# A change to a kernel

A Trainium2 kernel in Tile for eight cores. Each change is traced through the code before it is run; then its result is given, and at the end why.

## The inputs

From the reference program:

~~~python
kernel_name = 'mk_decoder_postln_d1_seqx_r8_4365b9'
~~~

The reference program's inputs, by name, type and shape, before any split over the cores:

~~~text
x: bfloat16 [8, 128, 128]
ctx_1024: bfloat16 [8, 77, 128]
L0_attn_w_qkv: bfloat16 [128, 3072]
L0_attn_w_conv: bfloat16 [16, 1, 13, 1]
L0_attn_w_fc: bfloat16 [1024, 128]
L0_attn_b_fc: bfloat16 [128]
L0_ffn_gate_w: bfloat16 [128, 8]
L0_ffn_w1: bfloat16 [8, 128, 512]
L0_ffn_b1: bfloat16 [8, 512]
L0_ffn_w2: bfloat16 [8, 512, 128]
L0_ffn_b2: bfloat16 [8, 128]
~~~

## The kernel

This version passes the check below.

~~~python
from concourse import mybir
import concourse.bass as bass
from concourse.libnrt import PhysicalAddress
from concourse.replica_groups import get_dma_mask_from_physical, logical_to_physical_core_id
F32 = mybir.dt.float32
F32R = mybir.dt.float32r
BF = mybir.dt.bfloat16
U32 = mybir.dt.uint32
ALU = mybir.AluOpType
ACTF = mybir.ActivationFunctionType
AX = mybir.AxisListType
PSUM = bass.MemoryType.PSUM
ET = mybir.EngineType
def input_shard_spec():
    ax = ("core_a", "core_b", "hbm")
    return {"x": (ax, None, None), "ctx_1024": (ax, None, None)}
def kernel(tc, ins, outs):
    nc = tc.nc
    with tc.tile_pool(name="sb", bufs=1) as sb, tc.tile_pool(name="pv", bufs=1, space=PSUM) as pvp, tc.tile_pool(
        name="ps", bufs=1, space=PSUM
    ) as psp:
        with tc.manual_schedule(engines={ET.PE, ET.DVE, ET.Activation, ET.Pool, ET.SP}):
            body(tc, nc, ins, outs, sb, pvp, psp)
def body(tc, nc, ins, outs, sb, pvp, psp):
    x = ins["x"].rearrange("o t d -> (o t) d")
    ctx = ins["ctx_1024"].rearrange("o t d -> (o t) d")
    wqkv = ins["L0_attn_w_qkv"]
    wconv = ins["L0_attn_w_conv"].rearrange("h a k b -> h (a k b)")
    wfc = ins["L0_attn_w_fc"]
    bfc = ins["L0_attn_b_fc"]
    gate = ins["L0_ffn_gate_w"]
    w1 = ins["L0_ffn_w1"]
    b1 = ins["L0_ffn_b1"]
    w2 = ins["L0_ffn_w2"]
    b2 = ins["L0_ffn_b2"]
    out = outs[0]
    V, S, G, T, Y = nc.vector, nc.scalar, nc.gpsimd, nc.tensor, nc.sync
    def st(shape, dt, name):
        return sb.tile(shape, dt, name=name)
    def ps(shape, name, slot):
        return psp.tile(shape, F32, name=name, tag=slot)
    def q32(k):
        return slice(32 * k, 32 * k + 32)
    def bc4(t):
        return t[:].rearrange("p (o j) -> p o j", o=1).to_broadcast([128, 4, 32])
    def free(later, earlier):
        tc.declare_no_dep(later.ins, earlier.ins, reason="both only read PSUM")
    def row3(ap):
        return ap.rearrange("p (n o) -> p n o", o=1)
    def last_bc(ap, n, k):
        return ap.rearrange("p (n o) -> p n o", o=1).to_broadcast([128, n, k])
    x_sb = st([128, 128], BF, "x_sb")
    Y.dma_start(out=x_sb[:], in_=x[:, :])
    wq = st([128, 1024], BF, "wq")
    S.dma_start(out=wq[:], in_=wqkv[:, 0:1024])
    wc_sb = st([16, 13], BF, "wc_sb")
    Y.dma_start(out=wc_sb[:], in_=wconv[:, :])
    wk = st([128, 1024], BF, "wk")
    Y.dma_start(out=wk[:], in_=wqkv[:, 1024:2048])
    wv = st([128, 1024], BF, "wv")
    Y.dma_start(out=wv[:], in_=wqkv[:, 2048:3072])
    wfc_sb = st([128, 8, 128], BF, "wfc_sb")
    Y.dma_start(out=wfc_sb[:], in_=wfc.rearrange("(c p) o -> p c o", p=128))
    ctx_sb = st([77, 128], BF, "ctx_sb")
    Y.dma_start(out=ctx_sb[:], in_=ctx[:, :])
    bfc_sb = st([128, 1], BF, "bfc_sb")
    Y.dma_start(out=bfc_sb[:], in_=bfc.rearrange("(d o) -> d o", o=1))
    gate_sb = st([128, 8], BF, "gate_sb")
    Y.dma_start(out=gate_sb[:], in_=gate[:, :])
    b1_sb = st([128, 8, 128], BF, "b1_sb")
    b2_sb = st([128, 8, 128], BF, "b2_sb")
    eye3 = st([128, 288], BF, "eye3")
    klBD = st([128, 8, 2, 32], F32, "klBD")
    qlBD = st([128, 8, 128], F32R, "qlBD")
    uBD = st([128, 8, 128], F32R, "uBD")
    wtile = st([128, 512], BF, "wtile")
    V.memset(wtile[:], 0.0)
    def fill(p, *cols):
        for n in cols:
            T.matmul(p[:, 0:n], lhsT=wtile[:, 0:128], rhs=wtile[:, 0:n], start=True, stop=True)
    def warm(name, slot, *cols):
        fill(ps([128, 512], name, slot), *cols)
    G.memset(eye3[:], 0.0)
    G.affine_select(out=eye3[:, 0:128], in_=eye3[:, 0:128], compare_op=ALU.not_equal, fill=1.0, base=0,
                    pattern=[[-1, 128]], channel_multiplier=1)
    G.affine_select(out=eye3[:, 160:288], in_=eye3[:, 160:288], compare_op=ALU.not_equal, fill=1.0, base=-127,
                    pattern=[[1, 128]], channel_multiplier=1)
    V.memset(klBD[:], 0.0)
    V.reduce_max(out=eye3[:, 128:160], in_=eye3[:, 0:128].rearrange("p (m l) -> p m l", l=4), axis=AX.X)
    V.memset(qlBD[:].bitcast(F32), 0.0)
    idf = st([128, 128], F32, "idf")
    V.tensor_copy(idf[:], eye3[:, 0:128])
    iq = st([128, 32], F32, "iq")
    iq35 = st([128, 32], F32, "iq35")
    iq6 = st([128, 32], F32, "iq6")
    iq275 = st([128, 32], F32, "iq275")
    i35, i6875, i275 = bc4(iq35), bc4(iq6), bc4(iq275)
    bones = st([128, 4, 32], F32, "bones")
    qsum = st([128, 4], F32, "qsum")
    aTI = st([128, 4, 64], F32, "aTI")
    onesf = st([1, 128], F32, "onesf")
    def small_consts():
        V.reduce_sum(out=qsum[:], in_=idf[:].rearrange("p (a b) -> p a b", a=4), axis=AX.X)
        V.reduce_sum(out=iq[:], in_=idf[:].rearrange("p (a b) -> p b a", a=4), axis=AX.X)
        V.tensor_scalar(iq35[:], iq[:], -3.5, None, ALU.mult)
        V.tensor_scalar(iq6[:], iq[:], 0.6875, None, ALU.mult)
        V.tensor_scalar(iq275[:], iq[:], 2.75, None, ALU.mult)
        V.tensor_copy(aTI[:, :, 32:64], bc4(iq))
        V.memset(onesf[:], 1.0)
    G.memset(uBD[:].bitcast(F32), 0.0)
    zero = st([128, 1024], BF, "zero")
    G.memset(zero[:].bitcast(F32), 0.0)
    G.memset(b1_sb[:].bitcast(F32), 0.0)
    G.memset(b2_sb[:].bitcast(F32), 0.0)
    mhalf = st([128, 1], F32, "mhalf")
    G.memset(mhalf[:], -0.5)
    euler = st([128, 1], F32, "euler")
    G.memset(euler[:], 2.718281828459045)
    onesb = st([128, 128], BF, "onesb")
    G.memset(onesb[:], 0.0)
    G.memset(onesb[0:1, :], 1.0)
    wpad = st([16, 256], F32, "wpad")
    G.memset(wpad[:], 0.0)
    idr = st([128, 128], F32R, "idr")
    G.tensor_copy(idr[:], eye3[:, 0:128])
    wpad_d = nc.dram_tensor("wpad_d", [16, 256], F32)
    tmat = st([128, 16, 128], F32, "tmat")
    cproj = st([128, 128], BF, "cproj")
    ctxP = st([128, 128], BF, "ctxP")
    ctxTr = st([128, 128], F32R, "ctxTr")
    ctxc = st([128, 128], F32R, "ctxc")
    ind4 = st([128, 4, 128], BF, "ind4")
    EPSC = (128 * 1e-5) ** 0.5
    c1 = st([128, 129], F32R, "c1")
    bfcb = st([128, 128], BF, "bfcb")
    def pool_consts():
        G.tensor_copy(wpad[:, 121:134], wc_sb[:, ::-1])
        G.tensor_scalar(wpad[:, 127:128], wpad[:, 127:128], 1.0, None, ALU.add)
        Y.dma_start(out=wpad_d[:, :], in_=wpad[:])
        Y.dma_start(out=b1_sb[0:4], in_=b1.rearrange("e (c f) -> c e f", c=4))
        Y.dma_start(out=b2_sb[0:1], in_=b2.rearrange("(o e) d -> o e d", o=1))
        G.tensor_copy(bones[:], last_bc(qsum[:], 4, 32))
        G.tensor_scalar(cproj[:], idf[:], -1.0 / 128, None, ALU.add)
        G.memset(ctxP[:], 0.0)
        G.memset(ctxTr[:].bitcast(F32), 0.0)
        G.memset(ctxc[:].bitcast(F32), 0.0)
        G.memset(c1[:, 128:129].bitcast(F32), EPSC)
    def banks(n, name, bank):
        return pvp.tile([128, n, 512], F32, name=name, tag=name, offset=2048 * bank)
    sim2 = banks(1, "sim2", 0)
    warm("warm0", "s3", 512, 512, 512, 512)
    xt_ps = ps([128, 288], "xt_ps", "s0")
    T.matmul(xt_ps[:], lhsT=x_sb[:], rhs=eye3[:], start=True, stop=True)
    warm("warm1", "s3", 512, 512)
    xlhi = st([128, 32], BF, "xlhi")
    V.tensor_copy(xlhi[:], xt_ps[:, 128:160])
    xllo = st([128, 32], BF, "xllo")
    V.tensor_tensor(xllo[:], xt_ps[:, 128:160], xlhi[:], op=ALU.subtract)
    small_consts()
    pool_consts()
    xt = st([128, 128], BF, "xt")
    S.copy(xt[:], xt_ps[:, 0:128])
    xtr = st([128, 128], BF, "xtr")
    S.copy(xtr[:], xt_ps[:, 160:288])
    kl_ps = ps([128, 8, 32], "kl_ps", "s1")
    ql_ps = ps([128, 8, 32], "ql_ps", "s2")
    for p, w in ((ql_ps, wq), (kl_ps, wk)):
        for c in range(8):
            T.matmul(p[:, c, :], lhsT=w[:, c * 128 : (c + 1) * 128], rhs=xlhi[:], start=True, stop=False)
            T.matmul(p[:, c, :], lhsT=w[:, c * 128 : (c + 1) * 128], rhs=xllo[:], start=False, stop=True)
    qlT = st([128, 8, 32], F32, "qlT")
    V.tensor_scalar(qlT[:], ql_ps[:], 1.0 / 32, None, ALU.mult)
    ck0 = S.activation(klBD[0:64, :, 0, :], kl_ps[0:64], ACTF.Copy, scale=0.25)
    ck1 = V.tensor_scalar(klBD[64:128, :, 1, :], kl_ps[64:128], 0.25, None, ALU.mult)
    free(ck1, ck0)
    kT = st([128, 8, 128], F32R, "kT")
    qT = st([128, 8, 128], F32R, "qT")
    v_sb = st([128, 1024], F32R, "v_sb")
    def proj_mm(name, w, rhs, hf, slot):
        p = ps([128, 4, 128], f"{name}{hf}", slot)
        for c in range(4):
            T.matmul(p[:, c, :], lhsT=w[:, (hf * 4 + c) * 128 : (hf * 4 + c + 1) * 128], rhs=rhs, start=True, stop=True)
        return p
    def v_mm(hf, slot):
        p = ps([128, 512], f"v{hf}", slot) if isinstance(slot, str) else slot
        T.matmul(p[:], lhsT=xt[:], rhs=wv[:, hf * 512 : hf * 512 + 512], start=True, stop=True)
        return p
    k0 = proj_mm("kT", wk, xt[:], 0, "s3")
    for c in range(8):
        T.matmul(sim2[q32(c % 4), 0, (c // 4) * 64 : (c // 4) * 64 + 64], lhsT=qlT[:, c, :],
                 rhs=klBD[:, c].rearrange("p e j -> p (e j)"), start=True, stop=True)
    s2 = sim2[:, 0, 0:128].rearrange("p (g j) -> p g j", j=32)
    mx2 = st([128, 4], F32, "mx2")
    V.tensor_reduce(mx2[:], s2, axis=AX.X, op=ALU.max)
    a_A = st([128, 4, 32], F32, "a_A")
    V.tensor_tensor(a_A[:], s2, last_bc(mx2[:], 4, 32), op=ALU.subtract)
    k1 = proj_mm("kT", wk, xt[:], 1, "s0")
    for e in range(2):
        dst = qlBD[64 * e : 64 * e + 64].rearrange("p (g b) (t e i) -> p g (b t) e i", b=2, t=2, e=2)[:, :, 0::3, e, :]
        S.activation(dst, ql_ps[64 * e : 64 * e + 64].rearrange("p (g b) i -> p g b i", b=2), ACTF.Copy, scale=1.0 / 32)
    S.copy(kT[:, 0:4, :], k0[:])
    S.activation(a_A[:], a_A[:], ACTF.Exp)
    S.copy(kT[:, 4:8, :], k1[:])
    al_ps = ps([128, 512], "al_ps", "s1")
    fill(al_ps, 512)
    p3 = ps([128, 4, 128], "sim3", "s2")
    def sim3_mm(lo, hi):
        for g in range(lo, hi):
            for b in range(2):
                T.matmul(p3[:, g, :], lhsT=qlBD[:, 2 * g + b, :], rhs=kT[:, 2 * g + b, :], start=b == 0, stop=b == 1)
    sim3_mm(0, 2)
    qp0 = proj_mm("qT", wq, xtr[:], 0, "s3")
    S.copy(qT[:, 0:4, :], qp0[:])
    kl8 = st([128, 8, 64], F32R, "kl8")
    G.tensor_scalar(kl8[:], klBD[:].rearrange("p c e j -> p c (e j)"), 0.125, None, ALU.mult)
    sm2 = st([128, 4], F32, "sm2")
    V.reduce_sum(out=sm2[:], in_=a_A[:], axis=AX.X)
    V.reciprocal(sm2[:], sm2[:])
    an = st([128, 4, 32], F32, "an")
    V.tensor_tensor(an[:], a_A[:], last_bc(sm2[:], 4, 32), op=ALU.mult)
    sim3_mm(2, 4)
    for r in range(4):
        T.matmul(al_ps[q32(r), 0:128], lhsT=bones[:, r, :], rhs=an[:].rearrange("p g j -> p (g j)"), start=True, stop=True)
    V.transpose(aTI[:, :, 0:32], an[:])
    mine = st([128, 1], F32, "mine")
    V.reduce_max(out=mine[:], in_=al_ps[:, 0:128], axis=AX.X)
    every = st([1, 32], F32, "every")
    with tc.collective(replica_groups=[list(range(8))], shared_outs=[every[:]], sems=1) as cc:
        (recv,) = cc.sems
        inc = cc.remote_dma_broadcast_einops(every[:], mine[0:128:32, :], remote_sem=recv, repeat="R p f -> S f (R p)")
        cc.wait_inc(recv, inc, acquire=[every[:]])
    grid = [(r, g) for r in range(4) for g in range(4)]
    ss = banks(4, "ss", 0)
    for r, g in grid:
        T.matmul(ss[q32(g), r, 64:128], lhsT=aTI[q32(r), g, 0:32], rhs=aTI[q32(r), g, :], start=True, stop=True)
    qp1 = proj_mm("qT", wq, xtr[:], 1, "s0")
    X = st([128, 4, 64], F32, "X0")
    S.copy(X[:], ss[:, :, 64:128])
    S.copy(qT[:, 4:8, :], qp1[:])
    ba_ps = ps([128, 4, 32], "ba_ps", "s3")
    for g, r in grid:
        T.matmul(ba_ps[q32(r), g, :], lhsT=aTI[q32(r), g, 0:32], rhs=aTI[q32(r), g, 0:32], start=True, stop=True)
    r0 = [banks(2, "r0a", 0), banks(2, "r0b", 2)]
    for g, r in grid:
        T.matmul(r0[g // 2][q32(r), g % 2, 0:64], lhsT=X[q32(g), r, 0:32], rhs=X[q32(g), r, :], start=True, stop=True)
    nm3 = st([128, 4], F32, "nm3")
    sm3 = st([128, 4], F32, "sm3")
    a3 = st([128, 4, 128], F32, "a3")
    V.tensor_reduce(nm3[:], p3[:], axis=AX.X, op=ALU.max, negate=True)
    XA = st([128, 4, 64], F32, "XA")
    V.tensor_scalar(XA[:, :, 32:64], an[:], -3.5, None, ALU.mult)
    V.tensor_scalar(XA[:, :, 0:32], ba_ps[:], -3.5, None, ALU.mult)
    c2 = st([128, 128], F32R, "c2")
    epsc = st([1, 1], F32, "epsc")
    iota8 = st([128, 8], F32, "iota8")
    gatef = st([128, 8], F32, "gatef")
    wfs = st([128, 8], F32, "wfs")
    wtr = st([128, 8, 64], F32, "wtr")
    G.memset(epsc[:], EPSC)
    G.memset(ind4[:].bitcast(F32), 0.0)
    G.affine_select(out=ind4[:], in_=ind4[:], compare_op=ALU.not_equal, fill=1.0, base=0,
                    pattern=[[-1, 4], [0, 128]], channel_multiplier=1)
    G.iota(iota8[:], pattern=[[1, 8]], base=0, channel_multiplier=0, allow_small_or_imprecise_dtypes=True)
    G.tensor_copy(gatef[:], gate_sb[:])
    def wtr_half(n):
        G.tensor_tensor(wtr[:, :, 0:n], wtr[:, :, 0:n], wtr[:, :, n : 2 * n], op=ALU.add)
    w1_sb = st([128, 8, 512], BF, "w1_sb")
    w2_sb = st([128, 8, 4, 128], BF, "w2_sb")
    G.tensor_copy(tmat[0:1, :, 0:1], row3(every[:, 0:16]))
    Y.dma_start(out=tmat[:], in_=bass.AP(wpad_d, 0, [[1, 128], [256, 16], [1, 128]]))
    G.tensor_copy(w1_sb[0:1, :, 0:1], row3(every[:, 0:8]))
    G.tensor_copy(w2_sb[0:1, :, 0, 0:1], row3(every[:, 0:8]))
    for hf in range(2):
        e4 = slice(hf * 4, hf * 4 + 4)
        Y.dma_start(out=w1_sb[:, e4, :], in_=w1[e4].rearrange("e d f -> d e f"))
        Y.dma_start(out=w2_sb[:, e4], in_=w2[e4].rearrange("e (c f) o -> f e c o", c=4))
    land = nc.dram_tensor("land", [1024, 128], BF)
    G.tensor_tensor(zero[0:1, 0:1], zero[0:1, 0:1], every[:, 0:1], op=ALU.mult)
    Y.dma_start(out=land[:, :].rearrange("(p a) d -> p (a d)", p=128), in_=zero[:])
    G.tensor_copy(bfcb[:], bfc_sb[:].to_broadcast([128, 128]))
    G.tensor_tensor(wtr[:], wfc_sb[:, :, 0:64], wfc_sb[:, :, 64:128], op=ALU.add)
    for n in (32, 16, 8, 4, 2):
        wtr_half(n)
    G.tensor_tensor(row3(wfs[:]), wtr[:, :, 0:1], wtr[:, :, 1:2], op=ALU.add)
    G.tensor_scalar(wfs[:], wfs[:], 1.0 / 128, None, ALU.mult)
    for g in range(4):
        S.activation(a3[:, g, :], p3[:, g, :], ACTF.Exp, bias=nm3[:, g : g + 1], accum_out=sm3[:, g : g + 1])
    T.matmul(al_ps[:, 128:160], lhsT=onesf[:], rhs=every[:], start=True, stop=True)
    hold = {"a3t": ps([128, 512], "a3t_ps", "s2")}
    p1 = ps([128, 16, 32], "sim1", "s3")
    def sim1_mm(lo, hi):
        for c in range(lo, hi):
            T.matmul(p1[:, 2 * c : 2 * c + 2, :].rearrange("p e j -> p (e j)"), lhsT=qT[:, c, :], rhs=kl8[:, c, :],
                     start=True, stop=True)
    sim1_mm(0, 4)
    vp0 = v_mm(0, "s0")
    sim1_mm(4, 8)
    fill(hold["a3t"], 512)
    sc = st([128, 4], F32, "sc")
    al, na4, a84 = (sc[:, k : k + 1] for k in range(1, 4))
    V.reduce_max(out=sc[:, 0:1], in_=al_ps[:, 128:160], axis=AX.X)
    V.reciprocal(al, sc[:, 0:1])
    Y84 = st([128, 4, 32], F32, "Y84")
    P84 = st([128, 4, 32], F32, "P84")
    S.activation(a84, al, ACTF.Copy, scale=0.84375)
    S.activation(Y84[:], X[:, :, 0:32], ACTF.Copy, scale=a84)
    S.activation(P84[:], X[:, :, 32:64], ACTF.Copy, scale=0.84375)
    S.copy(v_sb[:, 0:512], vp0[:])
    mx1 = st([128, 16], F32, "mx1")
    a1 = st([128, 16, 32], F32, "a1")
    a3r = st([128, 4, 128], F32R, "a3r")
    a3t = st([128, 4, 128], F32R, "a3t")
    sm1 = st([128, 16], F32, "sm1")
    a1n = st([128, 16, 32], F32, "a1n")
    A = st([128, 4, 128], F32R, "A")
    wff = st([128, 8, 128], F32R, "wff")
    f_B = st([128, 4, 128], F32, "f_B")
    def a3t_mm(lo, hi):
        for g in range(lo, hi):
            T.matmul(hold["a3t"][:, g * 128 : g * 128 + 128], lhsT=a3r[:, g, :], rhs=idr[:], start=True, stop=True)
    def u_mm(lo, hi):
        if lo == 0:
            hold["u"] = ps([128, 8, 64], "u_ps", "s1")
        for c in range(lo, hi):
            T.matmul(hold["u"][:, c, :], lhsT=v_sb[:, c * 128 : (c + 1) * 128],
                     rhs=a3t[:, c // 2, (c % 2) * 64 : (c % 2) * 64 + 64], start=True, stop=True)
    def f_mm(lo, hi):
        if lo == 0:
            hold["f"] = ps([128, 4, 128], "pf", "s2")
        for r in range(lo, hi):
            for b in range(2):
                T.matmul(hold["f"][:, r, :], lhsT=uBD[:, r + 4 * b, :], rhs=wff[:, r + 4 * b, :], start=b == 0, stop=b == 1)
    def at_mm(lo, hi):
        for g in range(lo, hi):
            for r in range(4):
                c, e = 4 * (g // 2) + r, g % 2
                T.matmul(hold["at"][q32(r), g * 128 : g * 128 + 128], lhsT=a1n[:, 2 * c + e, :], rhs=tmat[:, 2 * c + e, :],
                         start=True, stop=True)
    def consts(k):
        if k == 0:
            cx_ps = hold["cx"] = ps([128, 512], "cx_ps", "s1")
            T.matmul(cx_ps[:, 0:77], lhsT=ctx_sb[:], rhs=eye3[0:77, 0:77], start=True, stop=True)
            S.copy(ctxP[:, 0:77], cx_ps[:, 0:77])
        elif k == 1:
            cx_ps = hold["cx"]
            T.matmul(cx_ps[0:77, 128:256], lhsT=ctxP[:, 0:77], rhs=cproj[:], start=True, stop=True)
    def c1_init():
        c1_ps = hold["c1"] = ps([128, 128], "c1_ps", "s0")
        T.matmul(c1_ps[:], lhsT=xt[:], rhs=cproj[:], start=True, stop=False)
        T.matmul(c1_ps[:], lhsT=bfcb[:], rhs=cproj[:], start=False, stop=False)
    def u_evac():
        prev = None
        for b in range(2):
            for e in range(2):
                t = 2 * b + e
                cur = (V.tensor_copy if e else S.copy)(uBD[64 * e : 64 * e + 64, 4 * b : 4 * b + 4, 32 * t : 32 * t + 32],
                                                       hold["u"][64 * e : 64 * e + 64, 4 * b : 4 * b + 4, 32 * e : 32 * e + 32])
                if prev is not None:
                    free(cur, prev)
                prev = cur
    def gapA(it):
        if it == 1:
            consts(1)
            fill(hold["a3t"], 512, 512)
        elif it == 2:
            c1_init()
            hold["at"] = ps([128, 512], "at_ps", "s3")
            fill(hold["at"], 512, 512)
        elif it == 3:
            u_mm(5, 8)
            fill(hold["at"], 512)
        elif it == 4:
            at_mm(2, 3)
            f_mm(0, 1)
        elif it == 5:
            f_mm(2, 4)
    def gapB(it):
        if it == 0:
            hold["v1"] = v_mm(1, "s0")
            consts(0)
            fill(hold["a3t"], 512, 512)
        elif it == 1:
            a3t_mm(0, 4)
        elif it == 2:
            u_mm(0, 5)
            fill(hold["at"], 512)
        elif it == 3:
            at_mm(0, 2)
        elif it == 4:
            at_mm(3, 4)
            f_mm(1, 2)
        elif it == 5:
            hold["c1t"] = ps([128, 512], "c1t_ps", "s1")
            fill(hold["c1t"], 512, 512)
    def sideS2(it):
        if it == 0:
            V.tensor_scalar(na4, al, -0.25, None, ALU.mult)
            V.tensor_tensor(hold["Gh0"][:], Y84[:], i35, op=ALU.add)
            V.reciprocal(sm3[:], sm3[:])
            for g in range(4):
                S.activation(a3r[:, g, :], a3[:, g, :], ACTF.Copy, scale=sm3[:, g : g + 1])
            G.tensor_tensor(wff[:], wfc_sb[:], last_bc(wfs[:], 8, 128), op=ALU.subtract)
            V.reduce_max(out=mx1[:, 0:8], in_=p1[:, 0:8, :], axis=AX.X)
        elif it == 1:
            S.copy(ctxc[0:77, :], hold["cx"][0:77, 128:256])
            G.tensor_copy(ctxTr[:, 0:77], ctxP[:, 0:77])
            V.tensor_tensor(a1[:], p1[:], last_bc(mx1[:], 16, 32), op=ALU.subtract)
            S.activation(a1[:], a1[:], ACTF.Exp)
        elif it == 2:
            V.reduce_sum(out=sm1[:], in_=a1[:], axis=AX.X)
        elif it == 3:
            u_evac()
        elif it == 4:
            S.preload_act_table(ACTF.Gelu_apprx_tanh)
        elif it == 5:
            S.copy(A[:], hold["at"][:].rearrange("p (g t) -> p g t", g=4))
            S.activation(f_B[:], hold["f"][:], ACTF.Copy, scale=al)
    def sideS1(it):
        if it == 1:
            S.copy(v_sb[:, 512:1024], hold["v1"][:])
            V.reduce_max(out=mx1[:, 8:16], in_=p1[:, 8:16, :], axis=AX.X)
        elif it == 2:
            S.copy(a3t[:], hold["a3t"][:].rearrange("p (g t) -> p g t", g=4))
        elif it == 3:
            V.reciprocal(sm1[:], sm1[:])
            G.tensor_tensor(a1n[:], a1[:], last_bc(sm1[:], 16, 32), op=ALU.mult)
    Gm = None
    for it in range(6):
        last = it == 5
        D = st([128, 4, 32], F32, f"D{it % 2}")
        Tn = st([128, 4, 64], F32, f"Tn{it % 2}")
        Xn = st([128, 4, 64], F32, f"X{(it + 1) % 2}")
        Gn = st([128, 4, 32], F32, f"G{(it + 1) % 2}")
        Gh = st([128, 4, 32], F32, f"Gh{it % 2}")
        lo = 32 if last else 0
        if it == 0:
            hold["Gh0"] = Gh
            for k in range(2):
                V.scalar_tensor_tensor(Tn[:, 2 * k : 2 * k + 2], r0[k][:, :, 0:64], al, XA[:, 2 * k : 2 * k + 2],
                                       op0=ALU.mult, op1=ALU.add)
            for k in range(2):
                V.scalar_tensor_tensor(D[:, 2 * k : 2 * k + 2], Tn[:, 2 * k : 2 * k + 2, 0:32], al, i275[:, 0:2],
                                       op0=ALU.mult, op1=ALU.add)
        else:
            s1 = [banks(2, f"s1a{it}", 0), banks(2, f"s1b{it}", 2)]
            for g, r in grid:
                T.matmul(s1[g // 2][q32(r), g % 2, 0:64], lhsT=Gm[q32(g), r, :], rhs=X[q32(g), r, :], start=True, stop=True)
            if not last:
                V.scalar_tensor_tensor(Gh[:], X[:, :, 0:32], 0.84375, i35, op0=ALU.mult, op1=ALU.add)
            sideS1(it)
            gapA(it)
            for k in range(2):
                V.scalar_tensor_tensor(D[:, 2 * k : 2 * k + 2], s1[k][:, :, 0:32], 0.25, i6875[:, 0:2], op0=ALU.mult,
                                       op1=ALU.add)
            S.copy(Tn[:, 0:2, lo:64], s1[0][:, :, lo:64])
            V.tensor_copy(Tn[:, 2:4, lo:64], s1[1][:, :, lo:64])
        s2 = banks(4, f"s2_{it}", 0)
        for g in range(4):
            for r in range(4):
                T.matmul(s2[q32(g), r, 128 + lo : 192], lhsT=D[q32(r), g, :], rhs=Tn[q32(r), g, lo:64], start=True, stop=True)
        sideS2(it)
        gapB(it)
        if it == 0:
            V.scalar_tensor_tensor(Gn[:], s2[:, :, 128:160], na4, Gh[:], op0=ALU.mult, op1=ALU.add)
            V.scalar_tensor_tensor(Xn[:, :, 0:32], s2[:, :, 128:160], na4, Y84[:], op0=ALU.mult, op1=ALU.add)
            V.scalar_tensor_tensor(Xn[:, :, 32:64], s2[:, :, 160:192], -0.25, P84[:], op0=ALU.mult, op1=ALU.add)
        else:
            if not last:
                V.tensor_tensor(Gn[:], Gh[:], s2[:, :, 128:160], op=ALU.subtract)
            V.scalar_tensor_tensor(Xn[:, :, lo:64], X[:, :, lo:64], 0.84375, s2[:, :, 128 + lo : 192], op0=ALU.mult,
                                   op1=ALU.subtract)
        X, Gm = Xn, Gn
    XP = X
    zf_ps = [banks(2, "zfa", 0), banks(2, "zfb", 2)]
    for g, r in grid:
        T.matmul(zf_ps[g // 2][q32(r), g % 2, 0:128], lhsT=XP[q32(g), r, 32:64], rhs=f_B[q32(g), r, :], start=True, stop=True)
    ZF = st([128, 4, 128], F32R, "ZF")
    for k in range(2):
        V.tensor_copy(ZF[:, k, :], zf_ps[0][:, k, 0:128])
        S.copy(ZF[:, 2 + k, :], zf_ps[1][:, k, 0:128])
    fill(hold["c1t"], 512)
    c1_ps = hold["c1"]
    for g in (2, 0, 3, 1):
        T.matmul(c1_ps[:], lhsT=A[:, g, :], rhs=ZF[:, g, :], start=False, stop=g == 1)
    ybk = [banks(1, f"y{hf}", hf)[:, 0, :] for hf in range(2)]
    yps = {e: ybk[e % 2][:, e // 2 * 128 : e // 2 * 128 + 128] for e in range(4)}
    hps = {}
    def y_bank(hf):
        T.matmul(ybk[hf][:, 0:256].rearrange("p (e d) -> p e d", e=2), lhsT=onesb[:], rhs=b2_sb[:, hf:4:2, :], start=True,
                 stop=True)
    def h_bank(e, ap):
        hps[e] = ap
    def b1_pre(e):
        T.matmul(hps[e].rearrange("p (c t) -> p c t", c=4), lhsT=b1_sb[:, e, :], rhs=ind4[:], start=True, stop=False)
    h_bank(0, banks(1, "hp0", 2)[:, 0, :])
    h_bank(1, banks(1, "hp1", 3)[:, 0, :])
    junk = st([128, 129], F32, "junk")
    ms = st([128, 1], F32, "ms")
    V.tensor_copy(c1[:, 0:128], c1_ps[:])
    S.activation(junk[:], c1[:].bitcast(F32), ACTF.Square, scale=128 ** -0.5, accum_out=ms[:])
    rs1 = st([128, 1], F32, "rs1")
    G.tensor_tensor(rs1[:], ms[:], mhalf[:], op=ALU.pow)
    fill(ybk[0], 512)
    y_bank(0)
    c1t_ps = hold["c1t"][:, 0:128]
    T.matmul(c1t_ps, lhsT=c1[:, 0:128], rhs=idr[:], start=True, stop=True)
    c1T = st([128, 128], F32R, "c1T")
    V.tensor_copy(c1T[:], c1t_ps)
    fill(ybk[1], 512)
    y_bank(1)
    h_ps = ps([128, 128], "h_ps", "s3")
    T.matmul(h_ps[:], lhsT=c1T[:], rhs=ctxTr[:], start=True, stop=True)
    h_sb = st([128, 128], F32R, "h_sb")
    V.tensor_copy(h_sb[:], h_ps[:])
    dg1 = st([128, 128], F32R, "dg1")
    V.tensor_scalar(dg1[:], idf[:], rs1[:], None, ALU.mult)
    fill(hps[0], 512)
    b1_pre(0)
    hT_ps = ps([128, 128], "hT_ps", "s3")
    T.matmul(hT_ps[:], lhsT=h_sb[:], rhs=dg1[:], start=True, stop=True)
    ga = st([128, 128], F32R, "ga")
    S.activation(ga[:], hT_ps[:], ACTF.Gelu_apprx_tanh)
    r2_ps = ps([128, 129], "r2_ps", "s2")
    r2t_ps = ps([128, 128], "r2t_ps", "s0")
    T.matmul(r2_ps[:, 128:129], lhsT=onesf[:], rhs=epsc[:], start=True, stop=True)
    T.matmul(r2_ps[:, 0:128], lhsT=dg1[:], rhs=c1[:, 0:128], start=True, stop=False)
    T.matmul(r2t_ps[:], lhsT=c1[:, 0:128], rhs=dg1[:], start=True, stop=False)
    T.matmul(r2_ps[:, 0:128], lhsT=ga[:], rhs=ctxc[:], start=False, stop=True)
    T.matmul(r2t_ps[:], lhsT=ctxc[:], rhs=ga[:], start=False, stop=True)
    h_bank(2, ps([128, 512], "hp2", "s1")[:])
    fill(hps[1], 512)
    b1_pre(1)
    fill(hps[2], 512)
    b1_pre(2)
    def ln_stats(src, tag):
        bst = st([128, 6], F32, "bst" + tag)
        V.bn_stats(out=bst[:], in_=src)
        bag = st([128, 2], F32, "bag" + tag)
        V.bn_aggr(out=bag[:], in_=bst[:])
        rs = st([128, 1], F32, "rs" + tag)
        V.tensor_scalar(bag[:, 1:2], bag[:, 1:2], 1e-5, None, ALU.add)
        G.tensor_tensor(rs[:], bag[:, 1:2], mhalf[:], op=ALU.pow)
        return bag, rs
    ms2 = st([128, 1], F32, "ms2")
    S.activation(junk[:], r2_ps[:], ACTF.Square, scale=128 ** -0.5, accum_out=ms2[:])
    S.preload_act_table(ACTF.Gelu)
    V.tensor_copy(c2[:], r2_ps[:, 0:128])
    rs2 = st([128, 1], F32, "rs2")
    G.tensor_tensor(rs2[:], ms2[:], mhalf[:], op=ALU.pow)
    c2T = st([128, 128], F32, "c2T")
    V.tensor_copy(c2T[:], r2t_ps[:])
    dg2 = st([128, 128], F32R, "dg2")
    V.tensor_scalar(dg2[:], idf[:], rs2[:], None, ALU.mult)
    x2t_ps = ps([128, 128], "x2t_ps", "s3")
    h_bank(3, ps([128, 512], "hp3", "s0")[:])
    b1_pre(3)
    T.matmul(x2t_ps[:], lhsT=c2[:], rhs=dg2[:], start=True, stop=True)
    x2T = st([128, 128], BF, "x2T")
    V.tensor_copy(x2T[:], x2t_ps[:])
    lg_ps = ps([128, 8], "lg_ps", "s2")
    T.matmul(lg_ps[:], lhsT=c2T[:], rhs=gatef[:], start=True, stop=True)
    mx8 = st([128, 8], F32, "mx8")
    ix8 = st([128, 8], U32, "ix8")
    V.max(out=mx8[:], in_=lg_ps[:])
    ld = st([128, 8], F32, "ld")
    V.tensor_scalar(ld[:], lg_ps[:], mx8[:, 0:1], rs2[:], ALU.subtract, ALU.mult)
    V.max_index(out=ix8[:], in_max=mx8[:], in_values=lg_ps[:])
    x2 = st([128, 128], F32, "x2")
    V.tensor_scalar(x2[:], c2[:].bitcast(F32), rs2[:], None, ALU.mult)
    ixf = st([128, 1], F32, "ixf")
    V.tensor_copy(ixf[:], ix8[:, 0:1])
    ee = st([128, 8], F32, "ee")
    es = st([128, 1], F32, "es")
    ew = st([128, 1], F32, "ew")
    gt = st([128, 8], F32, "gt")
    def gates():
        S.activation(ee[:], ld[:], ACTF.Tanh, scale=-0.5)
        V.tensor_scalar(ee[:], ee[:], 1.0, None, ALU.add)
        V.reciprocal(ee[:], ee[:])
        V.reduce_sum(out=es[:], in_=ee[:], axis=AX.X)
        V.tensor_scalar(es[:], es[:], 2.0, -8.0, ALU.mult, ALU.add)
        V.reciprocal(ew[:], es[:])
        V.tensor_scalar(gt[:], iota8[:], ixf[:], ew[:], ALU.is_equal, ALU.mult)
    he = {}
    def w1_mm(e):
        for c in range(4):
            T.matmul(hps[e][:, c * 128 : c * 128 + 128], lhsT=w1_sb[:, e, c * 128 : (c + 1) * 128], rhs=x2T[:], start=False,
                     stop=c == 3)
        he[e] = sb.tile([128, 4, 128], BF, name=f"he{e}")
        S.activation(he[e][:], hps[e].rearrange("p (c t) -> p c t", c=4), ACTF.Gelu)
    acc = [x2, None]
    def w2_mm(e):
        y = yps[e]
        for c in range(4):
            T.matmul(y, lhsT=he[e][:, c, :], rhs=w2_sb[:, e, c, :], start=False, stop=c == 3, skip_group_check=True)
        nacc = st([128, 128], F32, f"acc{e}")
        k = e % 2 if e < 6 else 0
        if e == 6:
            sacc = st([128, 128], F32, "sacc")
            V.tensor_tensor(sacc[:], acc[0][:], acc[1][:], op=ALU.add)
            acc[0] = sacc
        if acc[k] is None:
            V.tensor_scalar(nacc[:], y, gt[:, e : e + 1], None, ALU.mult)
        else:
            V.scalar_tensor_tensor(nacc[:], y, gt[:, e : e + 1], acc[k][:], op0=ALU.mult, op1=ALU.add)
        acc[k] = nacc
    for e in range(4):
        w1_mm(e)
        if e == 0:
            gates()
    for e, ap in ((4, lambda: ps([128, 512], "hp4", "s3")[:]), (5, lambda: ps([128, 512], "hp5", "s2")[:]),
                  (6, lambda: banks(1, "hp6", 2)[:, 0, :]), (7, lambda: banks(1, "hp7", 3)[:, 0, :])):
        h_bank(e, ap())
        b1_pre(e)
        w1_mm(e)
        if e < 6:
            w2_mm(e - 4)
    w2_mm(2)
    w2_mm(3)
    for e, slot in ((4, "s1"), (5, "s0"), (6, "s3"), (7, "s2")):
        yps[e] = ps([128, 128], f"y{e}", slot)[:]
        T.matmul(yps[e], lhsT=onesb[:], rhs=b2_sb[:, e, :], start=True, stop=True)
        w2_mm(e)
    bag3, rs3 = ln_stats(acc[0][:], "3")
    o = st([128, 128], BF, "o")
    V.tensor_scalar(o[:], acc[0][:], bag3[:, 0:1], rs3[:], ALU.subtract, ALU.mult)
    with tc.collective(replica_groups=[list(range(8))], shared_outs=[land[:, :]], sems=1) as cc:
        (recv,) = cc.sems
        for arm in tc.SwitchCoreId([ET.Pool]):
            rank = arm.logical % 8
            base = arm.logical - rank
            phys = [logical_to_physical_core_id(base + q, arm.node_id_4) for q in range(8)]
            pa = PhysicalAddress.from_phys(phys[0], node_id=arm.node_id_4)
            masks = [get_dma_mask_from_physical(phys[q], phys[0]) for q in range(8)]
            cc.remote_dma(land[rank * 128 : rank * 128 + 128, :], o[:], remote_sem=recv, pid=pa.pnc, routing_id=pa.rid,
                          dma_engine_mask=masks[rank])
            if rank == 0:
                cc.wait_inc(recv, sum(m.bit_count() for m in masks), acquire=[land[:, :]])
    Y.dma_start(out=out.rearrange("r p f -> (r p) f"), in_=land[:, :])
~~~

## The check

Each version is built for the chip and then run in the instruction-level simulator with its race detector on. The run must end, and the outputs must be finite and agree with the reference within bounds. A version can fail by a data race, a semaphore race, a deadlock, NaN or inf, wrong values, a read of memory that it has not written, or a refusal by the build. The simulator fills memory that was never written with NaN and refuses most reads of bytes that still belong to an earlier tile. Tile gives a tile its slot at its first write; tiles of one tag take their slots in the order in which the code first writes them, while other ready work may be reordered; a deadlock over slots is found when the kernel is built.

## Change 1, to the kernel above

~~~diff
--- before.py
+++ after.py
@@ -131,7 +131,8 @@
     ctxc = st([128, 128], F32R, "ctxc")
     ind4 = st([128, 4, 128], BF, "ind4")
     EPSC = (128 * 1e-5) ** 0.5
-    c1 = st([128, 129], F32R, "c1")
+    epsc = st([1, 1], F32, "epsc")
+    c1 = st([128, 128], F32R, "c1")
     bfcb = st([128, 128], BF, "bfcb")
     def pool_consts():
         G.tensor_copy(wpad[:, 121:134], wc_sb[:, ::-1])
@@ -144,7 +145,7 @@
         G.memset(ctxP[:], 0.0)
         G.memset(ctxTr[:].bitcast(F32), 0.0)
         G.memset(ctxc[:].bitcast(F32), 0.0)
-        G.memset(c1[:, 128:129].bitcast(F32), EPSC)
+        G.memset(epsc[:], EPSC)
     def banks(n, name, bank):
         return pvp.tile([128, n, 512], F32, name=name, tag=name, offset=2048 * bank)
     sim2 = banks(1, "sim2", 0)
@@ -219,8 +220,8 @@
     an = st([128, 4, 32], F32, "an")
     V.tensor_tensor(an[:], a_A[:], last_bc(sm2[:], 4, 32), op=ALU.mult)
     sim3_mm(2, 4)
-    for r in range(4):
-        T.matmul(al_ps[q32(r), 0:128], lhsT=bones[:, r, :], rhs=an[:].rearrange("p g j -> p (g j)"), start=True, stop=True)
+    T.matmul(al_ps[:, 0:128], lhsT=bones[:].rearrange("p r j -> p (r j)"), rhs=an[:].rearrange("p g j -> p (g j)"),
+             start=True, stop=True)
     V.transpose(aTI[:, :, 0:32], an[:])
     mine = st([128, 1], F32, "mine")
     V.reduce_max(out=mine[:], in_=al_ps[:, 0:128], axis=AX.X)
@@ -233,30 +234,33 @@
     ss = banks(4, "ss", 0)
     for r, g in grid:
         T.matmul(ss[q32(g), r, 64:128], lhsT=aTI[q32(r), g, 0:32], rhs=aTI[q32(r), g, :], start=True, stop=True)
+    ba_ps = ss[:, :, 128:160]
+    for g, r in grid:
+        T.matmul(ba_ps[q32(r), g, :], lhsT=aTI[q32(r), g, 0:32], rhs=aTI[q32(r), g, 0:32], start=True, stop=True)
+    p1 = ps([128, 16, 32], "sim1", "s3")
+    def sim1_mm(lo, hi):
+        for c in range(lo, hi):
+            T.matmul(p1[:, 2 * c : 2 * c + 2, :].rearrange("p e j -> p (e j)"), lhsT=qT[:, c, :], rhs=kl8[:, c, :],
+                     start=True, stop=True)
+    sim1_mm(0, 4)
     qp1 = proj_mm("qT", wq, xtr[:], 1, "s0")
     X = st([128, 4, 64], F32, "X0")
     S.copy(X[:], ss[:, :, 64:128])
-    S.copy(qT[:, 4:8, :], qp1[:])
-    ba_ps = ps([128, 4, 32], "ba_ps", "s3")
-    for g, r in grid:
-        T.matmul(ba_ps[q32(r), g, :], lhsT=aTI[q32(r), g, 0:32], rhs=aTI[q32(r), g, 0:32], start=True, stop=True)
     r0 = [banks(2, "r0a", 0), banks(2, "r0b", 2)]
-    for g, r in grid:
-        T.matmul(r0[g // 2][q32(r), g % 2, 0:64], lhsT=X[q32(g), r, 0:32], rhs=X[q32(g), r, :], start=True, stop=True)
     nm3 = st([128, 4], F32, "nm3")
     sm3 = st([128, 4], F32, "sm3")
     a3 = st([128, 4, 128], F32, "a3")
     V.tensor_reduce(nm3[:], p3[:], axis=AX.X, op=ALU.max, negate=True)
     XA = st([128, 4, 64], F32, "XA")
-    V.tensor_scalar(XA[:, :, 32:64], an[:], -3.5, None, ALU.mult)
-    V.tensor_scalar(XA[:, :, 0:32], ba_ps[:], -3.5, None, ALU.mult)
+    mx1 = st([128, 16], F32, "mx1")
+    G.tensor_scalar(XA[:, :, 32:64], an[:], -3.5, None, ALU.mult)
+    V.tensor_scalar(XA[:, :, 0:32], ba_ps, -3.5, None, ALU.mult)
+    V.reduce_max(out=mx1[:, 0:8], in_=p1[:, 0:8, :], axis=AX.X)
     c2 = st([128, 128], F32R, "c2")
-    epsc = st([1, 1], F32, "epsc")
     iota8 = st([128, 8], F32, "iota8")
     gatef = st([128, 8], F32, "gatef")
     wfs = st([128, 8], F32, "wfs")
     wtr = st([128, 8, 64], F32, "wtr")
-    G.memset(epsc[:], EPSC)
     G.memset(ind4[:].bitcast(F32), 0.0)
     G.affine_select(out=ind4[:], in_=ind4[:], compare_op=ALU.not_equal, fill=1.0, base=0,
                     pattern=[[-1, 4], [0, 128]], channel_multiplier=1)
@@ -285,14 +289,12 @@
     G.tensor_scalar(wfs[:], wfs[:], 1.0 / 128, None, ALU.mult)
     for g in range(4):
         S.activation(a3[:, g, :], p3[:, g, :], ACTF.Exp, bias=nm3[:, g : g + 1], accum_out=sm3[:, g : g + 1])
+        if g == 0:
+            S.copy(qT[:, 4:8, :], qp1[:])
     T.matmul(al_ps[:, 128:160], lhsT=onesf[:], rhs=every[:], start=True, stop=True)
+    for g, r in grid:
+        T.matmul(r0[g // 2][q32(r), g % 2, 0:64], lhsT=X[q32(g), r, 0:32], rhs=X[q32(g), r, :], start=True, stop=True)
     hold = {"a3t": ps([128, 512], "a3t_ps", "s2")}
-    p1 = ps([128, 16, 32], "sim1", "s3")
-    def sim1_mm(lo, hi):
-        for c in range(lo, hi):
-            T.matmul(p1[:, 2 * c : 2 * c + 2, :].rearrange("p e j -> p (e j)"), lhsT=qT[:, c, :], rhs=kl8[:, c, :],
-                     start=True, stop=True)
-    sim1_mm(0, 4)
     vp0 = v_mm(0, "s0")
     sim1_mm(4, 8)
     fill(hold["a3t"], 512)
@@ -306,7 +308,6 @@
     S.activation(Y84[:], X[:, :, 0:32], ACTF.Copy, scale=a84)
     S.activation(P84[:], X[:, :, 32:64], ACTF.Copy, scale=0.84375)
     S.copy(v_sb[:, 0:512], vp0[:])
-    mx1 = st([128, 16], F32, "mx1")
     a1 = st([128, 16, 32], F32, "a1")
     a3r = st([128, 4, 128], F32R, "a3r")
     a3t = st([128, 4, 128], F32R, "a3t")
@@ -338,16 +339,19 @@
                          start=True, stop=True)
     def consts(k):
         if k == 0:
-            cx_ps = hold["cx"] = ps([128, 512], "cx_ps", "s1")
+            cx_ps = hold["cx"] = ps([128, 512], "cx_ps", "s2")
             T.matmul(cx_ps[:, 0:77], lhsT=ctx_sb[:], rhs=eye3[0:77, 0:77], start=True, stop=True)
             S.copy(ctxP[:, 0:77], cx_ps[:, 0:77])
+            G.tensor_copy(ctxTr[:, 0:77], ctxP[:, 0:77])
         elif k == 1:
-            cx_ps = hold["cx"]
-            T.matmul(cx_ps[0:77, 128:256], lhsT=ctxP[:, 0:77], rhs=cproj[:], start=True, stop=True)
+            T.matmul(hold["cx"][0:77, 128:256], lhsT=ctxP[:, 0:77], rhs=cproj[:], start=True, stop=True)
+        else:
+            S.copy(ctxc[0:77, :], hold["cx"][0:77, 128:256])
     def c1_init():
-        c1_ps = hold["c1"] = ps([128, 128], "c1_ps", "s0")
-        T.matmul(c1_ps[:], lhsT=xt[:], rhs=cproj[:], start=True, stop=False)
-        T.matmul(c1_ps[:], lhsT=bfcb[:], rhs=cproj[:], start=False, stop=False)
+        c1_ps = hold["c1"] = ps([128, 129], "c1_ps", "s0")
+        T.matmul(c1_ps[:, 128:129], lhsT=onesf[:], rhs=epsc[:], start=True, stop=True)
+        T.matmul(c1_ps[:, 0:128], lhsT=xt[:], rhs=cproj[:], start=True, stop=False)
+        T.matmul(c1_ps[:, 0:128], lhsT=bfcb[:], rhs=cproj[:], start=False, stop=False)
     def u_evac():
         prev = None
         for b in range(2):
@@ -360,7 +364,6 @@
                 prev = cur
     def gapA(it):
         if it == 1:
-            consts(1)
             fill(hold["a3t"], 512, 512)
         elif it == 2:
             c1_init()
@@ -377,7 +380,6 @@
     def gapB(it):
         if it == 0:
             hold["v1"] = v_mm(1, "s0")
-            consts(0)
             fill(hold["a3t"], 512, 512)
         elif it == 1:
             a3t_mm(0, 4)
@@ -387,11 +389,12 @@
         elif it == 3:
             at_mm(0, 2)
         elif it == 4:
-            at_mm(3, 4)
             f_mm(1, 2)
         elif it == 5:
+            at_mm(3, 4)
+            V.tensor_copy(A[:, 3, :], hold["at"][:, 384:512])
             hold["c1t"] = ps([128, 512], "c1t_ps", "s1")
-            fill(hold["c1t"], 512, 512)
+            fill(hold["c1t"], 512)
     def sideS2(it):
         if it == 0:
             V.tensor_scalar(na4, al, -0.25, None, ALU.mult)
@@ -400,10 +403,7 @@
             for g in range(4):
                 S.activation(a3r[:, g, :], a3[:, g, :], ACTF.Copy, scale=sm3[:, g : g + 1])
             G.tensor_tensor(wff[:], wfc_sb[:], last_bc(wfs[:], 8, 128), op=ALU.subtract)
-            V.reduce_max(out=mx1[:, 0:8], in_=p1[:, 0:8, :], axis=AX.X)
         elif it == 1:
-            S.copy(ctxc[0:77, :], hold["cx"][0:77, 128:256])
-            G.tensor_copy(ctxTr[:, 0:77], ctxP[:, 0:77])
             V.tensor_tensor(a1[:], p1[:], last_bc(mx1[:], 16, 32), op=ALU.subtract)
             S.activation(a1[:], a1[:], ACTF.Exp)
         elif it == 2:
@@ -413,8 +413,8 @@
         elif it == 4:
             S.preload_act_table(ACTF.Gelu_apprx_tanh)
         elif it == 5:
-            S.copy(A[:], hold["at"][:].rearrange("p (g t) -> p g t", g=4))
             S.activation(f_B[:], hold["f"][:], ACTF.Copy, scale=al)
+            S.copy(A[:, 0:3, :], hold["at"][:, 0:384].rearrange("p (g t) -> p g t", g=3))
     def sideS1(it):
         if it == 1:
             S.copy(v_sb[:, 512:1024], hold["v1"][:])
@@ -478,10 +478,11 @@
     for k in range(2):
         V.tensor_copy(ZF[:, k, :], zf_ps[0][:, k, 0:128])
         S.copy(ZF[:, 2 + k, :], zf_ps[1][:, k, 0:128])
+    consts(0)
     fill(hold["c1t"], 512)
     c1_ps = hold["c1"]
-    for g in (2, 0, 3, 1):
-        T.matmul(c1_ps[:], lhsT=A[:, g, :], rhs=ZF[:, g, :], start=False, stop=g == 1)
+    for g in (0, 2, 1, 3):
+        T.matmul(c1_ps[:, 0:128], lhsT=A[:, g, :], rhs=ZF[:, g, :], start=False, stop=g == 3)
     ybk = [banks(1, f"y{hf}", hf)[:, 0, :] for hf in range(2)]
     yps = {e: ybk[e % 2][:, e // 2 * 128 : e // 2 * 128 + 128] for e in range(4)}
     hps = {}
@@ -496,42 +497,37 @@
     h_bank(1, banks(1, "hp1", 3)[:, 0, :])
     junk = st([128, 129], F32, "junk")
     ms = st([128, 1], F32, "ms")
-    V.tensor_copy(c1[:, 0:128], c1_ps[:])
-    S.activation(junk[:], c1[:].bitcast(F32), ACTF.Square, scale=128 ** -0.5, accum_out=ms[:])
+    S.activation(junk[:], c1_ps[:], ACTF.Square, scale=128 ** -0.5, accum_out=ms[:])
+    consts(1)
+    consts(2)
+    V.tensor_copy(c1[:], c1_ps[:, 0:128])
     rs1 = st([128, 1], F32, "rs1")
     G.tensor_tensor(rs1[:], ms[:], mhalf[:], op=ALU.pow)
     fill(ybk[0], 512)
     y_bank(0)
-    c1t_ps = hold["c1t"][:, 0:128]
-    T.matmul(c1t_ps, lhsT=c1[:, 0:128], rhs=idr[:], start=True, stop=True)
-    c1T = st([128, 128], F32R, "c1T")
-    V.tensor_copy(c1T[:], c1t_ps)
     fill(ybk[1], 512)
-    y_bank(1)
-    h_ps = ps([128, 128], "h_ps", "s3")
-    T.matmul(h_ps[:], lhsT=c1T[:], rhs=ctxTr[:], start=True, stop=True)
-    h_sb = st([128, 128], F32R, "h_sb")
-    V.tensor_copy(h_sb[:], h_ps[:])
+    fill(hps[0], 512)
+    b1_pre(0)
     dg1 = st([128, 128], F32R, "dg1")
     V.tensor_scalar(dg1[:], idf[:], rs1[:], None, ALU.mult)
-    fill(hps[0], 512)
-    b1_pre(0)
+    r2_ps = ps([128, 129], "r2_ps", "s2")
+    r2t_ps = ps([128, 128], "r2t_ps", "s0")
+    T.matmul(r2t_ps[:], lhsT=c1[:], rhs=dg1[:], start=True, stop=True)
+    x1T = st([128, 128], F32R, "x1T")
+    V.tensor_copy(x1T[:], r2t_ps[:])
+    T.matmul(r2_ps[:, 128:129], lhsT=onesf[:], rhs=epsc[:], start=True, stop=True)
+    T.matmul(r2_ps[:, 0:128], lhsT=dg1[:], rhs=c1[:], start=True, stop=False)
     hT_ps = ps([128, 128], "hT_ps", "s3")
-    T.matmul(hT_ps[:], lhsT=h_sb[:], rhs=dg1[:], start=True, stop=True)
+    T.matmul(hT_ps[:], lhsT=ctxTr[:], rhs=x1T[:], start=True, stop=True)
     ga = st([128, 128], F32R, "ga")
     S.activation(ga[:], hT_ps[:], ACTF.Gelu_apprx_tanh)
-    r2_ps = ps([128, 129], "r2_ps", "s2")
-    r2t_ps = ps([128, 128], "r2t_ps", "s0")
-    T.matmul(r2_ps[:, 128:129], lhsT=onesf[:], rhs=epsc[:], start=True, stop=True)
-    T.matmul(r2_ps[:, 0:128], lhsT=dg1[:], rhs=c1[:, 0:128], start=True, stop=False)
-    T.matmul(r2t_ps[:], lhsT=c1[:, 0:128], rhs=dg1[:], start=True, stop=False)
+    fill(hps[1], 512)
     T.matmul(r2_ps[:, 0:128], lhsT=ga[:], rhs=ctxc[:], start=False, stop=True)
-    T.matmul(r2t_ps[:], lhsT=ctxc[:], rhs=ga[:], start=False, stop=True)
-    h_bank(2, ps([128, 512], "hp2", "s1")[:])
-    fill(hps[1], 512)
-    b1_pre(1)
-    fill(hps[2], 512)
-    b1_pre(2)
+    T.matmul(r2t_ps[:], lhsT=ctxc[:], rhs=ga[:], start=False, stop=True, skip_group_check=True)
+    for e, ap in ((2, lambda: ps([128, 512], "hp2", "s1")[:]), (4, lambda: ps([128, 512], "hp4", "s3")[:])):
+        h_bank(e, ap())
+    for e in (1, 2, 4):
+        b1_pre(e)
     def ln_stats(src, tag):
         bst = st([128, 6], F32, "bst" + tag)
         V.bn_stats(out=bst[:], in_=src)
@@ -551,20 +547,24 @@
     V.tensor_copy(c2T[:], r2t_ps[:])
     dg2 = st([128, 128], F32R, "dg2")
     V.tensor_scalar(dg2[:], idf[:], rs2[:], None, ALU.mult)
-    x2t_ps = ps([128, 128], "x2t_ps", "s3")
+    lg_ps = ps([128, 8], "lg_ps", "s0")
+    T.matmul(lg_ps[:], lhsT=c2T[:], rhs=gatef[:], start=True, stop=True)
+    lg = st([128, 8], F32, "lg")
+    V.tensor_copy(lg[:], lg_ps[:])
+    mx8 = st([128, 8], F32, "mx8")
+    V.max(out=mx8[:], in_=lg[:])
+    h_bank(5, ps([128, 512], "hp5", "s2")[:])
+    b1_pre(5)
+    x2t_ps = ybk[1][:, 256:384]
+    T.matmul(x2t_ps, lhsT=c2[:], rhs=dg2[:], start=True, stop=True)
+    x2T = st([128, 128], BF, "x2T")
+    V.tensor_copy(x2T[:], x2t_ps)
     h_bank(3, ps([128, 512], "hp3", "s0")[:])
     b1_pre(3)
-    T.matmul(x2t_ps[:], lhsT=c2[:], rhs=dg2[:], start=True, stop=True)
-    x2T = st([128, 128], BF, "x2T")
-    V.tensor_copy(x2T[:], x2t_ps[:])
-    lg_ps = ps([128, 8], "lg_ps", "s2")
-    T.matmul(lg_ps[:], lhsT=c2T[:], rhs=gatef[:], start=True, stop=True)
-    mx8 = st([128, 8], F32, "mx8")
     ix8 = st([128, 8], U32, "ix8")
-    V.max(out=mx8[:], in_=lg_ps[:])
     ld = st([128, 8], F32, "ld")
-    V.tensor_scalar(ld[:], lg_ps[:], mx8[:, 0:1], rs2[:], ALU.subtract, ALU.mult)
-    V.max_index(out=ix8[:], in_max=mx8[:], in_values=lg_ps[:])
+    V.tensor_scalar(ld[:], lg[:], mx8[:, 0:1], rs2[:], ALU.subtract, ALU.mult)
+    V.max_index(out=ix8[:], in_max=mx8[:], in_values=lg[:])
     x2 = st([128, 128], F32, "x2")
     V.tensor_scalar(x2[:], c2[:].bitcast(F32), rs2[:], None, ALU.mult)
     ixf = st([128, 1], F32, "ixf")
@@ -573,14 +573,13 @@
     es = st([128, 1], F32, "es")
     ew = st([128, 1], F32, "ew")
     gt = st([128, 8], F32, "gt")
-    def gates():
-        S.activation(ee[:], ld[:], ACTF.Tanh, scale=-0.5)
-        V.tensor_scalar(ee[:], ee[:], 1.0, None, ALU.add)
-        V.reciprocal(ee[:], ee[:])
-        V.reduce_sum(out=es[:], in_=ee[:], axis=AX.X)
-        V.tensor_scalar(es[:], es[:], 2.0, -8.0, ALU.mult, ALU.add)
-        V.reciprocal(ew[:], es[:])
-        V.tensor_scalar(gt[:], iota8[:], ixf[:], ew[:], ALU.is_equal, ALU.mult)
+    S.activation(ee[:], ld[:], ACTF.Tanh, scale=-0.5)
+    V.tensor_scalar(ee[:], ee[:], 1.0, None, ALU.add)
+    V.reciprocal(ee[:], ee[:])
+    V.reduce_sum(out=es[:], in_=ee[:], axis=AX.X)
+    V.tensor_scalar(es[:], es[:], 2.0, -8.0, ALU.mult, ALU.add)
+    V.reciprocal(ew[:], es[:])
+    V.tensor_scalar(gt[:], iota8[:], ixf[:], ew[:], ALU.is_equal, ALU.mult)
     he = {}
     def w1_mm(e):
         for c in range(4):
@@ -594,11 +593,7 @@
         for c in range(4):
             T.matmul(y, lhsT=he[e][:, c, :], rhs=w2_sb[:, e, c, :], start=False, stop=c == 3, skip_group_check=True)
         nacc = st([128, 128], F32, f"acc{e}")
-        k = e % 2 if e < 6 else 0
-        if e == 6:
-            sacc = st([128, 128], F32, "sacc")
-            V.tensor_tensor(sacc[:], acc[0][:], acc[1][:], op=ALU.add)
-            acc[0] = sacc
+        k = e % 2
         if acc[k] is None:
             V.tensor_scalar(nacc[:], y, gt[:, e : e + 1], None, ALU.mult)
         else:
@@ -606,24 +601,26 @@
         acc[k] = nacc
     for e in range(4):
         w1_mm(e)
-        if e == 0:
-            gates()
-    for e, ap in ((4, lambda: ps([128, 512], "hp4", "s3")[:]), (5, lambda: ps([128, 512], "hp5", "s2")[:]),
-                  (6, lambda: banks(1, "hp6", 2)[:, 0, :]), (7, lambda: banks(1, "hp7", 3)[:, 0, :])):
-        h_bank(e, ap())
-        b1_pre(e)
+        if e == 3:
+            y_bank(1)
+    for e in range(4, 8):
+        if e >= 6:
+            h_bank(e, banks(1, f"hp{e}", e - 4)[:, 0, :])
+            b1_pre(e)
         w1_mm(e)
-        if e < 6:
-            w2_mm(e - 4)
+        if e in (5, 6):
+            w2_mm(e - 5)
     w2_mm(2)
     w2_mm(3)
     for e, slot in ((4, "s1"), (5, "s0"), (6, "s3"), (7, "s2")):
         yps[e] = ps([128, 128], f"y{e}", slot)[:]
         T.matmul(yps[e], lhsT=onesb[:], rhs=b2_sb[:, e, :], start=True, stop=True)
         w2_mm(e)
-    bag3, rs3 = ln_stats(acc[0][:], "3")
+    r3 = st([128, 128], F32, "r3")
+    V.tensor_tensor(r3[:], acc[0][:], acc[1][:], op=ALU.add)
+    bag3, rs3 = ln_stats(r3[:], "3")
     o = st([128, 128], BF, "o")
-    V.tensor_scalar(o[:], acc[0][:], bag3[:, 0:1], rs3[:], ALU.subtract, ALU.mult)
+    V.tensor_scalar(o[:], r3[:], bag3[:, 0:1], rs3[:], ALU.subtract, ALU.mult)
     with tc.collective(replica_groups=[list(range(8))], shared_outs=[land[:, :]], sems=1) as cc:
         (recv,) = cc.sems
         for arm in tc.SwitchCoreId([ET.Pool]):
~~~

### Trace

1. Hunks in order.
- `epsc` is allocated early and memset in `pool_consts`; `c1` shrinks to 128 columns.
- The four `al_ps` matmuls become one.
- `ba_ps` becomes `ss[:, :, 128:160]` in banks 0-3; `p1` (tag s3) and `sim1_mm(0, 4)` move up; `r0` matmuls move after the `every` broadcast; `XA[:, :, 32:64]` moves to Pool; half of `mx1` moves up.
- `qT[:, 4:8]` copy follows the first `a3` Exp.
- `cx_ps` moves to tag s2, after ZF; `c1_ps` gains column 128.
- `at_mm(3, 4)` moves to `gapB(5)`; A is evacuated in two parts.
- Cross attention uses `x1T`; `c1T`, `h_ps`, `h_sb` go.
- `hp4`, `hp5` open earlier; `lg_ps` goes to s0 and is copied to `lg`; `x2t_ps` lies in `ybk[1][:, 256:384]`; `y_bank(1)` moves after `w1_mm(3)`; two accumulators join in `r3`.

2. Merged `al_ps`. `bones` is [128,4,32], so `p (r j)` has 128 columns; column 32r+j equals `qsum[:, r]`. Output partition 32r+j therefore receives what slice r gave. K=128, M=128, N=128: legal and equal.

3. `ba_ps` indices. `ba_ps[q32(r), g, :]` writes quadrant r, bank g, columns 128:160. X reads columns 64:128, so bytes do not overlap. The `start=True` clears bits, not data, and nothing accumulates here. `XA[:, :, 0:32]` reads the same [128,4,32] layout from four banks.

4. Do row tiles collide? The `ss` matmuls use row tile r and write bank r, quadrant g. The `ba` matmuls use row tile r and write bank g, quadrant r. Number them 0 to 31 in issue order: `ss` reaches bank b, quadrant q at 4b+q, and `ba` reaches the same place at 16+4b+q. First: bank 0 q0 at 0 and 16; middle: bank 2 q1 at 9 and 25; last: bank 3 q3 at 15 and 31. For bank 0 q3, row tile 0 is followed by row tile 3 with no semaphore. The Trainium skill's PSUM page says different row tiles must not write one bank at the same time, which is a real exposure. Its TensorE page says matmuls start and complete in program order, with about 4 ns between starts of packed tiles, and 15 matmuls lie between each pair. Within `ba`, four row tiles share a bank but each has its own quadrant. Overlap looks unlikely, yet no wait excludes it; this stays as the leading risk.

5. `r0` reuse of banks 0-3. Its first write must follow the readers of `ss`: `S.copy(X[:], ...)` and the V op on `ba_ps`. Both precede it in the code and wait for earlier PE work. PE stops first at the `every` matmul, which needs the collective, which needs `mine`, ahead on V. No cycle.

6. `p1` in s3. The preceding s3 tile is `qp0`, read by `S.copy(qT[:, 0:4, :], qp0[:])` earlier. `sim1_mm(0, 4)` reads `qT` chunks 0-3 and `kl8`, both produced before. `mx1[:, 0:8]` covers `p1` 0:8, exactly chunks 0-3. `sim1_mm(4, 8)` writes the same bank afterwards, and the tile dependency orders it behind that read. It needs `qT[:, 4:8]`, copied after Exp g=0, which needs only `nm3`. `vp0` in s0 waits for that same copy. No loop.

7. Pool's `XA[:, :, 32:64]` may stand behind the first collective. Its first reader is the `Tn` op, which needs `al` from `every` anyway. SBUF operands only: legal.

8. `c1_ps`. Column 128 is written with K=1 from `onesf` (`small_consts`) and `epsc` (`pool_consts`). The following `start=True` on 0:128 clears the bank's bits but keeps column 128's data; nothing later accumulates there. Columns 0:128 keep their bits through `g == 3`. Square reads 129 written columns; V then copies 128. Both read one tile, so the tracker orders ACT before V.

9. Tag s2: `p3`, `a3t`, `pf`, `cx_ps`, `r2_ps`, `hp5`, `y7`. `pf` is read by `f_B` in `sideS2(5)`, before `consts(0)`. `consts(1)` needs `ctxP`, copied on ACT before Square. `r2_ps` waits for the `ctxc` copy. Every first write stands after the previous tile's last reader. Tag s1 now goes `al_ps`, `u_ps`, `c1t`, `hp2`, `y4`; `al_ps` is last read by `sc`, before `u_mm(0, 5)`.

10. A. `sideS2(5)` copies groups 0:3 from columns 0:384, written by `at_mm` (0,2) and (2,3). `gapB(5)` then writes columns 384:512 and V copies `A[:, 3, :]`. The PE write waits for the ACT read, which waits for `f_mm(2, 4)`, issued in `gapA(5)`. V reaches `Xn` after that. Every group has a writer before the `c1` matmuls.

11. Cross attention algebra. `r2t_ps` = c1ᵀ·dg1 is the normalised x1ᵀ; `ctxTr`ᵀ·`x1T` is [ctx, token], equal to the old h transposed and scaled. Padded columns of `ctxTr` and rows of `ctxc` remain zero from `pool_consts`. The later `start=False` matmul into `r2t_ps` finds its bits set by the first matmul; no other `start=True` touches that bank between. `stop=True` has no effect on the bits, and the group check is skipped explicitly. V's read of `r2t_ps` precedes the add through `x1T`, hT and `ga`.

12. Tag s0: `c1_ps`, `r2t_ps`, `lg_ps`, `hp3`, `y5`. `lg_ps` follows the `c2T` copy; `hp3` follows the `lg` copy. V issues `lg`, max, then `x2T`; PE issues lg, b1(5), x2t, b1(3). The waits alternate without closing a cycle. Tag s3: `p1`, `at`, `hT`, `hp4`, `y6`; each predecessor's reader comes earlier.

13. `ybk[1]`. x2t writes 256:384 and V reads it before `y_bank(1)`. That call clears the bank and sets 0:256; then w2(1) uses 0:128 and w2(3) uses 128:256. No later `start=True` reaches that bank. `hp6`, `hp7` reuse banks 2 and 3 after Gelu of experts 0 and 1.

14. Experts: e=4 w1; e=5 w1, w2(0); e=6 w1, w2(1); e=7 w1; then 2, 3, 4-7. Each `he` exists first, and `b1_pre` runs for all eight. acc0 takes x2 and the even experts, acc1 the odd ones, and `r3` joins them. `gt` is ready before w2(0).

15. Weighing. No certain fault was met in slots, values or legality. The riskiest new access is the `ba` write into banks that `ss` filled from other row tiles; the line `for g, r in grid:` keeps 15 matmuls between equal bank and quadrant, and program-order completion makes overlap improbable. If that margin does not satisfy the detector, a PSUM bank conflict would come first. The forecast is a pass.

Verdict before the run: it passes the check (chance of passing: 73 in 100).

### Result

The version failed with a data race.

~~~text
concourse.bass_interp.WorkerRaceCondition: Worker process crashed during simulation: 1 (exit code 1), 2 (exit code 1), 3 (exit code 1), 4 (exit code 1), 5 (exit code 1), 6 (exit code 1), 7 (exit code 1), 8 (exit code 1)
Worker 1 raised bass_rust.PsumBankConflict: PSUM bank conflict (core 0): PE WRITE(ss_315) and the earlier PE WRITE(ss_315) both use PSUM bank 0, partitions 32-63, and nothing orders them: the earlier instruction is PE instruction #123 and engine PE is only synchronized with PE instructions through #102. PSUM collision: two Tensor Engine matmuls from different row tiles (stationary operands at SBUF partitions 0 and 32, tiling mode 32x32) write the same PSUM bank quadrant (partitions 32-63 and 32-63) without ordering. The PE array runs different row tiles of one tiling mode concurrently; on trn2 [cut]
Prior Instruction I-317 :  PE Matmult out=[dt.float32@ss_315_set+65600:[[2048, 32], [1, 64]]] in=[dt.float32@aTI_149_set+64:[[256, 32], [1, 64]], dt.float32@aTI_149_set+64:[[256, 32], [1, 32]]] start_tensor_calc=True stop_tensor_calc=True tile_size=(32, 32) tile_position=(0, 32)  layer=timed_kernel
Current Instruction I-333 :  PE Matmult out=[dt.float32@ss_315_set+65664:[[2048, 32], [1, 32]]] in=[dt.float32@aTI_149_set+8192:[[256, 32], [1, 32]], dt.float32@aTI_149_set+8192:[[256, 32], [1, 32]]] start_tensor_calc=True stop_tensor_calc=True tile_size=(32, 32) tile_position=(32, 32)  layer=timed_kernel
Prior Instruction Traceback:
File "kernel.py", line 23, in kernel
body(tc, nc, ins, outs, sb, pvp, psp)
File "kernel.py", line 236, in body
T.matmul(ss[q32(g), r, 64:128], lhsT=aTI[q32(r), g, 0:32], rhs=aTI[q32(r), g, :], start=True, stop=True)
~~~

## Trying a fix

Step 4 found it: I-317 is its `ss` access from row tile 0 to bank 0, quadrant 1 (#123); I-333 is the `ba` access there from row tile 32, columns 128:160. PE synchronization reaches only #102. `ba_ps` can go to another bank: `al_ps`, after `mine`. The message is cut.

~~~diff
--- before.py
+++ after.py
@@ -235,5 +235,5 @@
     for r, g in grid:
         T.matmul(ss[q32(g), r, 64:128], lhsT=aTI[q32(r), g, 0:32], rhs=aTI[q32(r), g, :], start=True, stop=True)
-    ba_ps = ss[:, :, 128:160]
+    ba_ps = al_ps[:, 256:384].rearrange("p (g j) -> p g j", g=4)
     for g, r in grid:
         T.matmul(ba_ps[q32(r), g, :], lhsT=aTI[q32(r), g, 0:32], rhs=aTI[q32(r), g, 0:32], start=True, stop=True)
~~~

Row tile r now writes only quadrant r of the `al_ps` bank. The same-bank dependency puts these writes after the Vector read for `mine`, and puts the `every` matmul after the `XA` read. Columns 256:384 are otherwise unused, slot s3 stays free for `p1`, and no wait closes a cycle. The risks are the mixed tiling modes in that bank and a later fault in the rewritten tail that the first stop hid. Chance of passing: 77 in 100.

The patched version passed the check.

The run confirms that the named collision is gone and that nothing later fails the check; the patched version was not run on a chip. The patch cures the fault. It gives up overlap: `ba`, with `sim1_mm(0, 4)` behind it on PE, now waits for `mine`. A separate s0 tile before `qp1`, with its `XA` read moved up, is another candidate; it was not run. The forecast's "otherwise unused" is false: `fill(al_ps, 512)` wrote those columns.

## Why change 1 failed

By the Trainium skill's PSUM page, different row tiles of one tiling mode must not write one bank quadrant unordered; other columns do not help. Before the change, `ba_ps` had its own s3 tile, each quadrant written by one row tile. A chip is exposed too: the page measured error 1004 at four or more columns, and these writes have 64 and 32. Whether this spacing collides was not run.

The trace in hindsight. Step 4 found the place and dismissed it: "15 matmuls lie between each pair" and "Overlap looks unlikely". It said itself that no wait excludes overlap, and still let distance and program-order completion stand in for ordering. Completing in order does not mean that the later matmul starts after the earlier ends. By the TensorE page, sixteen starts at about 4 ns are 64 ns, while one warm N=64 matmul takes about (398+64)/2.4 = 193 ns by its formula for a full-array bf16 matmul; these are 32x32 F32 matmuls, so the figures only illustrate the point.

Two of its sample pairs were also poor. Bank 0 q0 (0 and 16) and bank 3 q3 (15 and 31) use one row tile each; bank 2 q1 (9 and 25) conflicts, as do all twelve pairs with unequal bank and quadrant. The first of them in issue order is 1 and 17.

Step 15 ranked that risk first, then forecast a pass. The printed index maps show that `ss` and `r0` keep bank equal to row tile, and that the moved `ba_ps` breaks this. The patched version takes `ba_ps` out of those banks.

To carry over. When small matmuls are moved into a PSUM bank that others fill, tabulate row tile against bank and quadrant for both groups. Writes from two different row tiles of one tiling mode to one bank quadrant need a real wait or an explicit drain between them; intervening matmuls do not count as one.
